# A change to a kernel

A Trainium2 kernel in raw Bass. Each change is traced through the code before it is run; then its result is given, and at the end why.

## The inputs

The reference program's inputs, by name, type and shape:

~~~text
L0_attn_x: float32 [1, 2048, 128]
L0_attn_Wq: float32 [128, 1024]
L0_attn_bq: float32 [1024]
L0_attn_Wk: float32 [128, 1024]
L0_attn_bk: float32 [1024]
L0_attn_Wv: float32 [128, 1024]
L0_attn_bv: float32 [1024]
L0_attn_Wo: float32 [1024, 128]
L0_attn_bo: float32 [128]
L0_ffn_ln1_w: float32 [128]
L0_ffn_ln2_w: float32 [128]
L0_ffn_Wq: float32 [128, 128]
L0_ffn_bq: float32 [128]
L0_ffn_Wk: float32 [128, 32]
L0_ffn_bk: float32 [32]
L0_ffn_Wv: float32 [128, 32]
L0_ffn_bv: float32 [32]
L0_ffn_qn_w: float32 [8]
L0_ffn_kn_w: float32 [8]
L0_ffn_Wg: float32 [8, 8]
L0_ffn_bg: float32 [8]
L0_ffn_Wo: float32 [128, 128]
L0_ffn_bo: float32 [128]
L0_ffn_Wr: float32 [128, 8]
L0_ffn_br: float32 [8]
L0_ffn_W1: float32 [8, 128, 512]
L0_ffn_b1: float32 [8, 512]
L0_ffn_W2: float32 [8, 256, 128]
L0_ffn_b2: float32 [8, 128]
L1_attn_norm_w: float32 [128]
L1_attn_in_proj_w: float32 [772, 128]
L1_attn_conv_w: float32 [256, 4]
L1_attn_conv_b: float32 [256]
L1_attn_A_log: float32 [4]
L1_attn_D: float32 [4]
L1_attn_dt_bias: float32 [4]
L1_attn_out_proj_w: float32 [128, 256]
L1_ffn_w1_w: float32 [512, 128]
L1_ffn_w1_s: float32 [512]
L1_ffn_w2_w: float32 [512, 128]
L1_ffn_w2_s: float32 [512]
L1_ffn_h1_w: float32 [512, 512]
L1_ffn_h1_s: float32 [512]
L1_ffn_h2_w: float32 [512, 512]
L1_ffn_h2_s: float32 [512]
L1_ffn_w3_w: float32 [128, 512]
L1_ffn_w3_s: float32 [128]
~~~

## The kernel

This version passes the check below. Parts that the changes do not touch are left out, as marked.

~~~python
from contextlib import ExitStack
import numpy as np
import concourse.bass as bass
import concourse.mybir as mybir
F32 = mybir.dt.float32
F32R = mybir.dt.float32r
I32, U32 = mybir.dt.int32, mybir.dt.uint32
BF16 = mybir.dt.bfloat16
ALU = mybir.AluOpType
ACT = mybir.ActivationFunctionType
X_AXIS = mybir.AxisListType.X
P = 128
T = 2048
D = 128
NT = T // P
TB = 512
NB = T // TB
TPB = TB // P
# ... lines 19 to 27 left out
DI, NH, PD = 256, 4, 64
KW = 4
MI = DI // P
FH = 512
FO = FH // P
# ... lines 33 to 48 left out
    def mark(self, instruction):
        instruction.then_inc(self.sem, 1)
        self.n += 1
        return self.n
    def settle(self):
        self.eng.wait_ge(self.sem, self.n)
    def alone(self, instruction):
        self.mark(instruction)
        self.settle()
def over(ap, n):
    return ap.unsqueeze(len(ap.shape)).broadcast_to(list(ap.shape) + [n])
def product(pe, dst, w, x, start, stop):
    (wh, wl), (xh, xl) = w, x
    pe.matmul(dst, wh, xh, start=start, stop=False)
    pe.matmul(dst, wh, xl, start=False, stop=False)
    return pe.matmul(dst, wl, xh, start=False, stop=stop)
def along(ap, n):
    return ap.unsqueeze(1).broadcast_to([ap.shape[0], n] + list(ap.shape[1:]))
def build(nc, io, out):
    ctx = ExitStack()
    with ctx:
# ... lines 70 to 73 left out
        res = sb("res", NT * D)[:, :].rearrange("p (i d) -> p i d", i=NT)
# ... lines 75 to 78 left out
        with ExitStack() as first_names:
            xn, xnT, row, r1, r2, r3 = (first_names.enter_context(nc.sbuf_tensor(name, [P, cols], F32))
                                    for name, cols in sizes)
        xnr, xnTr, rowr, r1r, r2r, r3r = (sb(name + "r", cols, F32R) for name, cols in sizes)
# ... lines 83 to 106 left out
        convw = row[:, 284:292].rearrange("p (m k) -> p m k", m=MI)
        convb = row[:, 292:294]
        d2 = row[:, 294:296]
# ... lines 110 to 125 left out
        khl = r2r[:, 19200:19712].rearrange("p (i g s r d) -> p i g s r d", i=TPB, g=NKV, s=2, r=2)
        khl_f = r2r[:, 19200:19712].bitcast(F32).rearrange("p (i g s r d) -> p i g s r d", i=TPB, g=NKV, s=2, r=2)
        keysT = r2r[:, 19712:20224]
# ... lines 129 to 140 left out
        kst = r2r[:, 0:8192].rearrange("p (g t) -> p g t", g=NKV)
        qst = r2r[:, 8192:16384].rearrange("p (g t) -> p g t", g=NKV)
# ... lines 143 to 171 left out
        h2 = [a[:, 0:D] for a in h2_rows]
        token_columns = [a[:, at:at + HOME * n].rearrange("p (i c) -> p i c", i=n)[:, :, D]
# ... lines 174 to 176 left out
        w1h, w1l = r1r[:, 0:4096], r2r[:, 16384:20480]
# ... lines 178 to 200 left out
        EARLY_TILES, LATE_TILES = slice(0, NT - TPB), slice(NT - TPB, NT)
# ... lines 202 to 205 left out
        ysb = r3[:, 0:SLOTS * D].rearrange("p (t d) -> p t d", t=SLOTS)
# ... lines 207 to 218 left out
        xsh, xsl = r1r[:, 8192:8192 + SLOTS * D], r1r[:, 11136:11136 + SLOTS * D]
        athf = r2[:, 13312:13824].rearrange("p (b f) -> p b f", b=2)
        xsf = r1[:, 8192:8192 + AHEAD * D]
        inp = r2[:, 0:772]
        owT = r2[:, 772:1028].rearrange("p (m d) -> p m d", m=MI)
# ... lines 224 to 228 left out
        f12f, f12hf, f12lf = r2[:, 1028:2052], r2r[:, 18500:19524], r2r[:, 1028:2052]
        fh1h = r1r[:, 4096:6144].rearrange("p (k o) -> p k o", k=FO)
        fh1l = r2r[:, 2052:4100].rearrange("p (k o) -> p k o", k=FO)
        fh2h = [xnTr[:, 0:512], xnTr[:, 512:1024], r2r[:, 19524:20036], rowr[:, 384:896]]
        fh2l = r2r[:, 4100:6148].rearrange("p (k o) -> p k o", k=FO)
        fah = r1r[:, 6144:8192].rearrange("p (k t) -> p k t", k=FO)
        fal = r2r[:, 6660:8708].rearrange("p (k t) -> p k t", k=FO)
        fbh = r2r[:, 14336:16384].rearrange("p (k t) -> p k t", k=FO)
        fbl = r2r[:, 8708:10756].rearrange("p (k t) -> p k t", k=FO)
        xnTh, xnTl = xnr[:, :], r2r[:, 12292:14340]
        FSPLIT = [(f12f, f12hf, f12lf)] + [(fh2[:, k, :], fh2h[k], fh2l[:, k, :]) for k in range(FO)] + [(fh1, fh1h, fh1l)]
        fa = r2[:, 6660:8708].rearrange("p (k t) -> p k t", k=FO)
        fb = r2[:, 8708:10756].rearrange("p (k t) -> p k t", k=FO)
        fth = r2[:, 10756:11780].rearrange("p (b t) -> p b t", b=2)
        PAD = KW - 1
        xsTh, xsTl = r2r[:, 6660:6660 + PAD + T], r2r[:, 8711:8711 + PAD + T]
        xs = r2[:, 10762:11786].rearrange("p (i d) -> p i d", i=2 * TPB)
        cdiag = r2[:, 14336:15360].rearrange("p (m k j) -> p m k j", m=MI, k=KW)
        ctap = r3[:, 7024:8048].rearrange("p (m k j) -> p m k j", m=MI, k=KW)
        ctaph, ctapl = (r2r[:, 14336 + a:15360 + a].rearrange("p (m k j) -> p m k j", m=MI, k=KW) for a in (0, 1024))
        inh = r3r[:, 9216:9732]
        wzh, wCh, wBh, wBdh = inh[:, 0:256], inh[:, 256:384], inh[:, 384:512], inh[:, 384:516]
        wzl, wCl, wBl, wBdl = (r2r[:, a:b] for a, b in ((0, 256), (512, 640), (640, 768), (640, 772)))
# ... lines 252 to 254 left out
        z2 = r1[:, 0:4096].rearrange("p (m t) -> p m t", m=MI)
        xc = r1[:, 8200:12296].rearrange("p (m t) -> p m t", m=MI)
        CT = r1[:, 12296:14344]
# ... lines 258 to 262 left out
        c0 = k0 + 1536
        fc = [r3[:, k0 + 512:k0 + 1024], r3[:, k0 + 1024:k0 + 1536], xnT[:, 1024:1536], xnT[:, 1536:2048]]
        av2 = r3[:, 2400:2528].rearrange("p (r i h) -> p r i h", r=2, i=NT)
        cum_hi, cum_hi_f = r2r[:, 20292:20420], r2r[:, 20292:20420].bitcast(F32)
        cum_parts = consts[:, 2 * P:3 * P]
        cum_rows = [r3r[:, 9760:10016].rearrange("p (h t) -> p h t", h=2),
                    r2r[:, 20036:20292].rearrange("p (h t) -> p h t", h=2)]
        chunk_row = rowr[:, 0:NT]
        head_row = row[:, 20:24]
# ... lines 272 to 280 stand in the diff
        yg = r3[:, c0 + 5632:c0 + 6144].rearrange("p (b m t) -> p b m t", b=2, m=MI)
        ps = ctx.enter_context(nc.psum_tensor("ps", [P, 8, 512], F32))
        vw_rows = nc.dram_tensor("summary_value_rows", (HEADS * NC, D), F32, kind="Internal").ap()
        hbuf = nc.dram_tensor("rows_by_expert", (ROWS, DT), F32, kind="Internal").ap()
        bias_dram = nc.dram_tensor("bias_parts", (3, 5 * E, P), BF16, kind="Internal").ap()
        tbuf = nc.dram_tensor("rows_by_token", (1 + T + SLOTS * P, D), F32, kind="Internal").ap()
        s_x = [sem(f"x_loaded{i}") for i in range(4)]
        s_const = sem("consts_loaded")
# ... lines 289 to 395 left out
        s_ce = sem("chunk_exponentials")
        s_cm = sem("chunk_operands_from_pool")
        s_cx = sem("chunk_operands_from_dve")
        s_cy = sem("chunk_outputs")
        s_cg = sem("chunk_gated")
        s_ch = sem("chunk_state_ready")
        s_co = sem("chunk_projected")
        s_ca = sem("chunk_added")
# ... lines 404 to 412 left out
        s_f4 = sem("ffn_down_products")
# ... lines 414 to 529 left out
        NCH = NT
# ... lines 531 to 544 left out
        def ffn_bank(what, b, o, part=0):
            return FFN_BANKS[what, b, o][part][0]
# ... lines 547 to 555 left out
        def _(sp):
# ... lines 557 to 574 left out
            for dst, name in ((bq0, "a_bq"), (bk0, "a_bk"), (bv0, "a_bv")):
                sp.dma_start(dst, io[name]).then_inc(s_w0, 16)
            sp.dma_start(cmask, io["cmask"]).then_inc(s_w0, 16)
            sp.dma_start(bo0_bc, io["a_bo"].broadcast_to([P, D])).then_inc(s_w0, 16)
# ... lines 579 to 581 left out
            for dst, name in ((wo, "f_Wo"), (wr, "f_Wr"), (ln2, "f_ln2"), (bgc, "f_bgc")):
                sp.dma_start(dst, io[name]).then_inc(s_wrest, 16)
            for dst, name, n in ((bo_bc, "f_bo", D), (br_bc, "f_br", E), (rank, "rank", E)):
                sp.dma_start(dst, io[name].broadcast_to([P, n])).then_inc(s_wrest, 16)
# ... lines 586 to 637 left out
            for q in range(3):
                at = slice(32 * q, 32 * q + E)
# ... lines 640 to 643 left out
            for dst, name in ((inp, "s_inT"), (f1, "g_w1T"), (f2, "g_w2T"),
                              (normw, "s_norm"), (convb, "s_convb"), (d2, "s_D"),
                              (w1s, "g_w1s"), (w2s, "g_w2s"), (h1s, "g_h1s"), (h2s, "g_h2s")):
                sp.dma_start(dst, io[name]).then_inc(s_l1w, 16)
            sp.dma_start(owT, io["s_outT"].rearrange("(m p) d -> p m d", p=P)).then_inc(s_l1w, 16)
            for dst, name in ((fh1, "g_h1T"), (fh2, "g_h2T"), (f3, "g_w3T")):
                sp.dma_start(dst, io[name].rearrange("(k p) o -> p k o", p=P)).then_inc(s_l1w, 16)
            for dst, name, n in ((dtb, "s_dtb", NH), (alog, "s_Alog", NH), (w3s_bc, "g_w3s", D)):
                sp.dma_start(dst, io[name].broadcast_to([P, n])).then_inc(s_l1w, 16)
# ... lines 653 to 662 left out
            for b in range(NB):
                sp.wait_ge(s_fin, b + 1)
                n = TPB if b < NB - 1 else TPB - 1
                sp.dma_start(out[TB * b:TB * b + P * n, :].rearrange("(i p) d -> p i d", p=P),
                             res[:, TPB * b:TPB * b + n, :]).then_inc(s_out, 16)
            sp.wait_ge(s_fin, NB + 1)
            sp.dma_start(out[T - P:T, :], res[:, NT - 1, :]).then_inc(s_out, 16)
            sp.wait_ge(s_out, 16 * (NB + 1))
        @block.gpsimd
        def _(pool):
# ... lines 673 to 680 left out
            pool.sem_inc(s_vp, 1)
            pool.wait_ge(s_const, 16)
            at = slice(0, 32)
            step.alone(pool.tensor_copy(selk[at].rearrange("p (j y) -> p j y", j=REP), along(ident[at, at], REP)))
            pool.sem_inc(s_sel, 1)
# ... lines 686 to 720 left out
            for i in range(NT - TPB, NT):
                rows_scattered(i)
                pool.sem_inc(s_pace, 1)
# ... lines 724 to 728 left out
            pool.memset(hst, 0.0).then_inc(s_ch, 1)
            for b in range(NB):
                pool.wait_ge(s_xn2, TPB * (b + 1))
                blk = slice(TPB * b, TPB * b + TPB)
                pool.tensor_tensor(res[:, blk, :], res[:, blk, :], xn[:, blk, :], ALU.add).then_inc(s_xnd, 1)
# ... lines 734 to 737 left out
            for i in range(NCH):
                b = i % 2
                if i >= 2:
                    pool.wait_ge(s_cy, i - 1)
# ... lines 742 to 753 stand in the diff
            def block_roots(b):
                at = slice(TPB * b, TPB * b + TPB)
                act.wait_ge(s_var, 2 * b + 1)
                act.activation(sd[:, at], mv[:, at, 1], ACT.Sqrt, bias=LN_EPS).then_inc(s_sd, 1)
# ... lines 758 to 778 left out
            act.activation(warm[:, 1:2], warm[:, 0:1], ACT.Exp)
# ... lines 780 to 788 left out
            def first_slots_copied(n):
                act.wait_ge(s_exT, n // 2 + 1)
                cols_ = slice(2 * P * n, min(2 * P * n + 2 * P, AHEAD * P))
# ... lines 792 to 805 left out
            def first_rows_copied(t):
                act.wait_ge(s_dn, t + 1)
                at = P * (t % 2)
                act.activation(ysb[:, t, :], ps[:, 6, at:at + D], ACT.Copy).then_inc(s_yev, 1)
            for k in range(LAST_STEP + 1):
                for n in (2 * k, 2 * k + 1):
# ... lines 812 to 817 left out
                    act.activation(probs[:, n % PBUFS, :, :], ps[:, b:b + 2, :], ACT.Exp
                                   ).then_inc(s_exp, 1)
                if k in SUMM_EXP:
# ... lines 821 to 823 left out
                    act.activation(blk, blk, ACT.Exp).then_inc(s_ex, 1)
# ... lines 825 to 858 left out
            for step_ in range(AHEAD, SLOTS + 2):
# ... lines 860 to 864 left out
                if step_ >= AHEAD + 2:
                    t = step_ - 2
                    act.wait_ge(s_dn, t + 1)
                    act.activation(ysb[:, t, :], ps[:, 6 + t % 2, 0:D], ACT.Copy).then_inc(s_yev, 1)
# ... lines 869 to 891 left out
            def tokens_read(b):
                for k in range(2):
                    act.wait_ge(s_pj, proj_done(f"D{k}", b))
                    act.activation(btd[:, TPB * b + 2 * k:TPB * b + 2 * k + 2, :],
                                   ps[:, proj_bank(f"D{k}", b), 0:264].rearrange("p (i c) -> p i c", c=132), ACT.Copy
                                   ).then_inc(s_pja, 1)
            def states_read(b):
                for what, dst in (("C", CT), ("B", BT)):
                    act.wait_ge(s_pj, proj_done(what, b))
                    act.activation(dst[:, b * TB:b * TB + TB], ps[:, proj_bank(what, b), :], ACT.Copy
                                   ).then_inc(s_pja, 1)
            def z_gates(b):
                for k in range(2):
                    act.wait_ge(s_pj, proj_done(f"z{k}", b))
                    act.activation(z2[:, k, b * TB:b * TB + TB], ps[:, proj_bank(f"z{k}", b), :], ACT.Silu
                                   ).then_inc(s_z2, 1)
            def convolved(b):
                for m in range(MI):
                    act.wait_ge(s_pj, proj_done(f"c{m}", b))
                    act.activation(xc[:, m, b * TB:b * TB + TB], ps[:, proj_bank(f"c{m}", b), :], ACT.Silu,
                                   bias=convb[:, m:m + 1]).then_inc(s_cvr, 1)
            def xn_high(b):
                act.wait_ge(s_pj, proj_done("T", b))
                act.wait_ge(s_xnd, b + 1)
                act.activation(xnTh[:, b * TB:b * TB + TB], ps[:, proj_bank("T", b), :], ACT.Copy
# ... lines 917 to 935 left out
            act.activation(ea, alog, ACT.Exp).then_inc(s_dtb, 1)
            act.activation(dl, dl, ACT.Exp).then_inc(s_dtb, 1)
# ... lines 938 to 941 left out
            def up_tanh(b, o):
# ... lines 943 to 946 left out
                act.activation(fth[:, n % 2, :], ps[:, ffn_bank("UP", b, o), :], ACT.Tanh, scale=w1sh[:, o:o + 1]
# ... lines 948 to 953 left out
            def middle_gelu(b, o):
# ... lines 955 to 958 left out
                act.activation(fb[:, o, :], ps[:, ffn_bank("MID1", b, o), :], ACT.Gelu, scale=h1s[:, o:o + 1]
# ... lines 960 to 962 left out
            def last_gelu(b, o):
                act.wait_ge(s_f3, FO * b + o + 1)
                if b:
                    act.wait_ge(s_f4, b)
                act.activation(fc[o], ps[:, ffn_bank("MID2", b, o), :], ACT.Gelu, scale=h2s[:, o:o + 1]
                               ).then_inc(s_fg3, 1)
            def decays(i):
                b = i % 2
                act.wait_ge(s_cd, NH * (i + 1))
# ... lines 972 to 980 stand in the diff
            for o in range(1, FO):
                up_tanh(0, o)
                gated_high(0, o - 1)
            for b in range(NB):
# ... lines 985 to 999 left out
        def _(pe):
# ... lines 1001 to 1038 left out
            def first_slots_transposed(tiles_of):
                pe.wait_ge(s_hse, 16 * AHEAD)
                for t in tiles_of:
                    at = P * (t % 4)
                    m = pe.transpose(ps[:, 0, at:at + P], hs_[:, t, 0:D], ident)
                m.then_inc(s_exT, 1)
            expert_of = {}
            def first_up(t):
                e = expert_of[t] = pe.value_load(expert_i[0:1, t:t + 1], min_val=0, max_val=E - 1)
                dst = ps[:, 2 + t % 2, :]
# ... lines 1049 to 1051 left out
                pe.matmul(dst, pick[0:STACK, t:t + 1].broadcast_to([STACK, P]), biases[:, 0:2 * HID],
                          start=True, stop=False)
                pe.matmul(dst, xsf[:, P * t:P * t + P], w1f[:, bass.ds(e * (2 * HID), 2 * HID)],
# ... lines 1055 to 1063 left out
            def first_down(t):
                e = expert_of[t]
                dst = ps[:, 6, P * (t % 2):P * (t % 2) + D]
# ... lines 1067 to 1069 left out
                pe.matmul(dst, pick[0:STACK, t:t + 1].broadcast_to([STACK, P]), biases[:, 2 * HID:],
                          start=True, stop=False)
                for c in range(FC):
                    m = pe.matmul(dst, athf[:, t % 2, P * c:P * c + P], w2f[:, bass.ds(e * (FC * D) + c * D, D)],
# ... lines 1074 to 1280 left out
            for step_ in range(AHEAD, SLOTS + 2):
                if step_ < SLOTS:
# ... lines 1283 to 1285 left out
                    dst = ps[:, 2 + t % 2, :]
                    x = slice(P * t, P * t + P)
                    pe.wait_ge(s_xsl, (t - AHEAD) // GROUP + 1)
                    pe.wait_ge(s_moea, t - 1)
                    pe.matmul(dst, pick[0:STACK, t:t + 1].broadcast_to([STACK, P]), biases[:, 0:2 * HID],
                              start=True, stop=False)
                    pe.matmul(dst, xsh[:, x], w1h[:, cols_], start=False, stop=False)
                    pe.matmul(dst, xsh[:, x], w1l[:, cols_], start=False, stop=False)
                    pe.matmul(dst, xsl[:, x], w1h[:, cols_], start=False, stop=True).then_inc(s_up, 1)
# ... lines 1295 to 1297 left out
                if step_ >= AHEAD + 2:
                    t = step_ - 2
                    e = expert_of[t]
                    dst = ps[:, 6 + t % 2, 0:D]
                    pe.wait_ge(s_amh, t + 1)
                    pe.wait_ge(s_yev, t - 1)
                    pe.matmul(dst, pick[0:STACK, t:t + 1].broadcast_to([STACK, P]), biases[:, 2 * HID:],
                              start=True, stop=False)
                    for c in range(FC):
                        m = pe.matmul(dst, athf[:, t % 2, P * c:P * c + P], w2f[:, bass.ds(e * (FC * D) + c * D, D)],
                                      start=False, stop=(c == FC - 1))
                    m.then_inc(s_dn, 1)
                if AHEAD + 1 <= step_ <= SLOTS:
# ... lines 1311 to 1314 left out
                    else:
                        pe.wait_ge(s_amh, AHEAD)
                        pe.wait_ge(s_tap, MI)
# ... lines 1318 to 1327 left out
            pe.wait_ge(s_tap, MI + 2)
            pe.wait_ge(s_flo, FO + 3)
            def bank_free(unit):
                for bank, before in FFN_BANKS[unit]:
                    if before is None:
                        continue
# ... lines 1334 to 1342 left out
            def up(b, o):
                bank_free(("UP", b, o))
                x = (xnTh[:, b * TB:b * TB + TB], xnTl[:, b * TB:b * TB + TB])
                for i in range(2):
                    cols_ = slice(FH * i + P * o, FH * i + P * o + P)
                    m = product(pe, ps[:, ffn_bank("UP", b, o, i), :], (f12hf[:, cols_], f12lf[:, cols_]), x,
                                start=True, stop=True)
                m.then_inc(s_fu, 1)
            for what, b in PROJ:
# ... lines 1352 to 1387 left out
                elif what in ("z0", "z1"):
                    cols_ = slice(P * int(what[1]), P * int(what[1]) + P)
                    product(pe, ps[:, bank, :], (wzh[:, cols_], wzl[:, cols_]), x, start=True, stop=True
                            ).then_inc(s_pj, 1)
                elif what in ("c0", "c1"):
                    m_ = int(what[1])
                    for k in range(KW):
                        at = slice(b * TB + k, b * TB + k + TB)
                        m = product(pe, ps[:, bank, :], (ctaph[:, m_, k, :], ctapl[:, m_, k, :]),
# ... lines 1397 to 1403 left out
                else:
                    pe.wait_ge(s_av, 1)
                    pe.matmul(ps[:, bank, 0:NT * NH], tri, av.rearrange("p i h -> p (i h)"), start=True, stop=True)
                    pe.matmul(ps[:, bank, P:2 * P], av2.rearrange("p r i h -> p (r i h)"), tri, start=True, stop=True
                              ).then_inc(s_pj, 1)
            def middle(b, o):
                bank_free(("MID1", b, o))
                out_cols = slice(P * o, P * o + P)
                if not b:
                    pe.wait_ge(s_fh1, FO)
                for k in range(FO):
                    pe.wait_ge(s_fal, FO * b + k + 1)
                    m = product(pe, ps[:, ffn_bank("MID1", b, o), :], (fh1h[:, k, out_cols], fh1l[:, k, out_cols]),
                                (fah[:, k, :], fal[:, k, :]), start=(k == 0), stop=(k == FO - 1))
                m.then_inc(s_f2, 1)
            def last(b, o):
                bank_free(("MID2", b, o))
                out_cols = slice(P * o, P * o + P)
                for k in range(FO):
                    pe.wait_ge(s_fbl, FO * b + k + 1)
                    m = product(pe, ps[:, ffn_bank("MID2", b, o), :], (fh2h[k][:, out_cols], fh2l[:, k, out_cols]),
                                (fbh[:, k, :], fbl[:, k, :]), start=(k == 0), stop=(k == FO - 1))
                m.then_inc(s_f3, 1)
            def down(b):
                bank_free(("DOWN", b, 0))
                pe.wait_ge(s_fg3, FO * (b + 1))
                for i in range(TPB):
                    joined = TPB * b + i == NCH - 1
                    dst = ps[:, 3, 0:D] if joined else ps[:, ffn_bank("DOWN", b, 0), P * i:P * i + P]
                    if joined:
                        pe.wait_ge(s_ca, NCH - 1)
                    for k in range(FO):
                        m = pe.matmul(dst, fc[k][:, P * i:P * i + P], f3[:, k, :], start=(k == 0),
                                      stop=(k == FO - 1 and not joined))
                    if TPB * b + i == NCH - 2:
                        m.then_inc(s_f4, 1)
                if b == NB - 1:
                    pe.wait_ge(s_cg, NCH)
                    for m_ in range(MI):
                        m = pe.matmul(dst, yg[:, (NCH - 1) % 2, m_, :], owT[:, m_, :], start=False, stop=(m_ == MI - 1))
                m.then_inc(s_f4, 1)
            def chunk(i):
                if i:
                    pe.wait_ge(s_cx, 2 * i)
                    pe.wait_ge(s_ce, 2 * i)
                toks = slice(P * i, P * i + P)
                pe.matmul(ps[:, 0, 0:P], BT[:, toks], CT[:, toks], start=True, stop=True)
                for m_ in range(MI):
                    pe.transpose(ps[:, 0, P + P * m_:2 * P + P * m_], xc[:, m_, toks], ident)
                for half in range(2):
                    m = pe.matmul(ps[:, 1, 2 * P * half:2 * P * half + 2 * P].rearrange("p (h t) -> p h t", h=2),
                                  chunk_row[:, i:i + 1].broadcast_to([P, P]), cum_rows[half], start=True, stop=True)
# ... lines 1456 to 1469 stand in the diff
                              start=True, stop=True).then_inc(s_cst, 1)
            def projected(i):
                pe.wait_ge(s_cg, i + 1)
                if i:
                    pe.wait_ge(s_ca, i)
                for m_ in range(MI):
                    m = pe.matmul(ps[:, 3, 0:D], yg[:, i % 2, m_, :], owT[:, m_, :],
                                  start=(m_ == 0), stop=(m_ == MI - 1))
                m.then_inc(s_co, 1)
            def chunk_units(s):
                if s % 2:
                    state(s // 2)
                    if s // 2 + 1 < NCH:
                        chunk(s // 2 + 1)
                elif s:
                    projected(s // 2 - 1)
            pe.wait_ge(s_cvr, 2 * NB)
            for o in range(1, FO):
                up(0, o)
            pe.wait_ge(s_pja, len(READ_BY_ACT))
            pe.wait_ge(s_pjv, len(READ_BY_DVE))
            pe.wait_ge(s_cumr, 2)
            chunk(0)
# ... lines 1493 to 1509 left out
        def _(dve):
            step = Steps(dve, s_v)
            def statistics(b):
                dve.wait_ge(s_x[b], 16)
                for i in range(TPB * b, TPB * b + TPB):
                    step.mark(dve.bn_stats(stats[:, i, :], res[:, i, :]))
# ... lines 1516 to 1519 left out
            def normed(b):
                at = slice(TPB * b, TPB * b + TPB)
                dve.wait_ge(s_sd, 2 * b + 1)
                step.alone(dve.reciprocal(rstd[:, at], sd[:, at]))
                for i in range(TPB * b, TPB * b + TPB):
                    dve.tensor_scalar(xn[:, i, :], res[:, i, :], mv[:, i, 0:1], rstd[:, i:i + 1],
# ... lines 1526 to 1528 left out
            def scales(b):
                at = slice(TPB * b, TPB * b + TPB)
# ... lines 1531 to 1560 left out
            def values_placed(b):
# ... lines 1562 to 1567 left out
                dve.sem_inc(s_vp, 1)
# ... lines 1569 to 1580 left out
            def keys_split(b, pieces=range(2)):
                flat = rot.rearrange("p i h d -> p (i h) d")
                if 0 in pieces:
# ... lines 1584 to 1586 left out
                    step.alone(dve.tensor_tensor(flat, flat, over(inverse_, QD), ALU.mult))
# ... lines 1588 to 1596 left out
                dve.sem_inc(s_ksplit, 1)
            def split(b):
# ... lines 1599 to 1603 left out
                dve.sem_inc(s_split, 1)
# ... lines 1605 to 1662 left out
            def tokens_of_slots(tiles_of):
                at = slice(tiles_of.start, tiles_of.stop)
                step.alone(dve.scalar_tensor_tensor(lead_t[:, at], hs_[:, at, D], 0.0, unused[:, at], ALU.is_equal, ALU.mult))
                dve.tensor_tensor(token_u[:, at], lead_t[:, at], hs_[:, at, D], ALU.add).then_inc(s_tok, 1)
# ... lines 1667 to 1740 left out
            def bias_split(piece):
                if not piece:
                    step.alone(dve.memset(biases, 0.0))
                    dve.sem_inc(s_biasz, 1)
                    return
                rest = bias_rows if piece == 1 else bias_rest
                for q in (range(0, 1), range(1, 3))[piece - 1]:
# ... lines 1748 to 1751 left out
                    dve.sem_inc(s_bpart, 1)
# ... lines 1753 to 1787 left out
            def taps_on_diagonals(m):
# ... lines 1789 to 1792 left out
                if m == MI - 1:
                    dve.sem_inc(s_diag, 1)
# ... lines 1795 to 1813 left out
            for _, kind, n in events:
# ... lines 1815 to 1820 left out
                if kind == 2:
# ... lines 1822 to 1827 left out
                    dve.tensor_tensor(by_head(pr[:, n % 2], n), blk, over(total, w), ALU.mult).then_inc(s_pr, 1)
# ... lines 1829 to 1877 left out
                if kind == 11:
                    rows_scaled(range(2 * n, 2 * n + 2))
                    if 2 * n + 2 == NT - TPB:
                        dve.sem_inc(s_h2, 1)
# ... lines 1882 to 1905 left out
                if what == "SCORE":
# ... lines 1907 to 1911 left out
                    dve.tensor_tensor(blk, by_tile(bank, u), along(g0[:, :, 0:w], count), ALU.add).then_inc(s_mr, 1)
# ... lines 1913 to 1917 left out
                    dve.tensor_tensor(heads, heads, over(largest, w), ALU.subtract).then_inc(s_sub, 1)
# ... lines 1919 to 1924 left out
                elif what == "QKV":
# ... lines 1926 to 1930 left out
                    dve.sem_inc(s_mr, 1)
                elif what == "KEYS":
                    dve.wait_ge(s_krep, key_rows(which - 1))
                    step.alone(dve.tensor_copy(keysT, bank))
                    dve.sem_inc(s_kc, 1)
                    dve.sem_inc(s_mr, 1)
# ... lines 1937 to 1939 left out
                elif what == "KV":
                    dve.wait_ge(s_pad, 2)
                    for src, bias_, bd, scale in ((0, bk0, kbd, HD ** -0.5), (256, bv0, vbd, 1.0)):
# ... lines 1943 to 1948 left out
                        dve.sem_inc(s_kbd, 1)
                    dve.sem_inc(s_mr, 1)
                elif what in ("GMAT", "G0", "VW"):
                    dst = {"GMAT": gmat, "G0": g0, "VW": vw}[what]
                    dve.tensor_copy(dst.rearrange("p a b -> p (a b)"), bank).then_inc(s_mr, 1)
                    if what == "VW":
                        dve.memset(zeros, 0.0).then_inc(s_blank, 1)
                elif what == "ATT":
# ... lines 1957 to 1971 left out
                    dve.sem_inc(s_mr, 1)
                elif what == "WO":
                    blk = xn[:, TPB * which:TPB * which + TPB, :]
                    dve.tensor_tensor(blk, blk, bank.rearrange("p (i d) -> p i d", d=D), ALU.add).then_inc(s_mr, 1)
# ... lines 1976 to 1986 left out
                    if which == NB - 1:
                        dve.sem_inc(s_var, 1)
                elif what in ("OT", "XT"):
                    dve.tensor_copy(oT, bank).then_inc(s_mr, 1)
                elif what == "BIAS":
                    step.alone(dve.tensor_copy(bias_rows[0:4 * E, :], bank[0:4 * E, 0:P]))
                    dve.sem_inc(s_mr, 1)
                elif what == "COUNT":
# ... lines 1995 to 1997 left out
                    dve.sem_inc(s_mr, 1)
# ... lines 1999 to 2007 left out
            dve.sem_inc(s_h2, 1)
# ... lines 2009 to 2051 left out
            def scales_prepared():
                step.mark(dve.tensor_reduce(row_sums, ident.rearrange("p (q h) -> p q h", h=NH), X_AXIS, ALU.add))
                step.mark(dve.tensor_reduce(head_row, ident.rearrange("p (q h) -> p h q", h=NH), X_AXIS, ALU.add))
                step.mark(dve.tensor_tensor(f3, f3, along(w3s_bc, FO), ALU.mult))
# ... lines 2056 to 2059 left out
            def residual_added(q):
                blk = slice(TPB * q, TPB * q + TPB)
                step.mark(dve.tensor_tensor(res[:, blk, :], res[:, blk, :], xn[:, blk, :], ALU.add))
            def input_low():
                dve.wait_ge(s_inh, 2)
                step.mark(dve.tensor_tensor(wzl, inp[:, 0:256], wzh, ALU.subtract))
                step.mark(dve.tensor_tensor(r2r[:, 512:772], inp[:, 512:772], inh[:, 256:516], ALU.subtract))
                step.settle()
                dve.sem_inc(s_inp, 1)
# ... lines 2069 to 2079 left out
            for m in range(MI):
                taps_scaled(m)
            for step_ in range(AHEAD, SLOTS + 1):
# ... lines 2083 to 2093 left out
                if step_ in (AHEAD + 7, AHEAD + 8):
                    dve.wait_ge(s_tap, MI)
# ... lines 2096 to 2103 left out
            def normalised(q):
                dve.wait_ge(s_yg[q], 16)
                blk = slice(TPB * q, TPB * q + TPB)
                step.alone(dve.tensor_tensor(res[:, blk, :], res[:, blk, :], tg[:, blk, :], ALU.add))
                for i in range(TPB * q, TPB * q + TPB):
                    step.mark(dve.bn_stats(stats[:, i, :], res[:, i, :]))
# ... lines 2110 to 2121 left out
                for i in range(TPB):
                    t = TPB * q + i
                    dve.tensor_scalar(xs[:, TPB * (q % 2) + i, :], res[:, t, :], mv[:, t, 0:1], inverse[:, q, 1, i:i + 1],
                                      ALU.subtract, ALU.mult).then_inc(s_xs, 1)
            def xs_low(b):
                dve.wait_ge(s_xsTh, b + 1)
                at = slice(PAD + b * TB, PAD + b * TB + TB)
                dve.tensor_tensor(xsTl[:, at], ps[:, proj_bank("XS", b), :], xsTh[:, at], ALU.subtract
                                  ).then_inc(s_pjv, 1)
            def centred(b):
                for t in range(TPB * b, TPB * b + TPB):
                    dve.tensor_scalar(xn[:, t, :], res[:, t, :], mv[:, t, 0:1], inverse[:, b, 0, t % TPB:t % TPB + 1],
                                      ALU.subtract, ALU.mult).then_inc(s_xn2, 1)
            def xn_low(b):
                dve.wait_ge(s_xnTh, b + 1)
                toks = slice(b * TB, b * TB + TB)
                dve.tensor_tensor(xnTl[:, toks], ps[:, proj_bank("T", b), :], xnTh[:, toks], ALU.subtract
                                  ).then_inc(s_pjv, 1)
            def up_gated(b, o):
# ... lines 2141 to 2144 left out
                dve.scalar_tensor_tensor(fa[:, o, :], fth[:, n % 2, :], 1.0, ps[:, ffn_bank("UP", b, o), :],
                                         ALU.add, ALU.mult).then_inc(s_fm, 1)
                dve.wait_ge(s_fm, n + 1)
                dve.scalar_tensor_tensor(fa[:, o, :], fa[:, o, :], s12[:, o:o + 1],
                                         ps[:, ffn_bank("UP", b, o, 1), :], ALU.mult, ALU.mult).then_inc(s_fg, 1)
# ... lines 2150 to 2156 left out
            step.alone(dve.tensor_tensor(du, btd[:, :, P:P + NH], along(dtb, NT), ALU.add))
# ... lines 2158 to 2165 left out
            step.alone(dve.scalar_tensor_tensor(av, dt, -1.0, along(ea, NT), ALU.mult, ALU.mult))
            dve.tensor_copy(av2, along(av.rearrange("p i h -> p (i h)"), 2).rearrange(
# ... lines 2168 to 2179 left out
            step.mark(dve.tensor_copy(cums, bank[:, 0:NT * NH].rearrange("p (i h) -> p i h", i=NT)))
# ... lines 2181 to 2186 left out
            for half in range(2):
                dve.tensor_tensor(cum_rows[half], along(cum_parts, 2), over(head_row[:, 2 * half:2 * half + 2], P),
# ... lines 2189 to 2193 left out
            def middle_low(b, o):
                dve.wait_ge(s_fbh, FO * b + o + 1)
                dve.tensor_tensor(fbl[:, o, :], fb[:, o, :], fbh[:, o, :], ALU.subtract).then_inc(s_fbl, 1)
            def chunk_started(i):
# ... lines 2198 to 2204 stand in the diff
                                      0.0, ALU.subtract, ALU.min).then_inc(s_cd, 1)
                dve.tensor_tensor(gm[:, b, :], ps[:, 0, 0:P], tri, ALU.mult).then_inc(s_cx, 1)
                step.mark(dve.tensor_tensor(dtx[:, b], ps[:, 0, P:P + DI].rearrange("p (h d) -> p h d", h=NH),
                                            over(dt_f[:, NH * i:NH * i + NH], PD), ALU.mult))
            def weighted(i):
                b = i % 2
                step.settle()
                if i == NCH - 1:
                    dve.sem_inc(s_cx, 1)
                    return
                dve.wait_ge(s_ce, 2 * i + 1)
                dve.tensor_tensor(dtw[:, b], dtx[:, b], over(ed[:, b, :, P - 1], PD), ALU.mult).then_inc(s_cx, 1)
            def state_carried(i):
                b = i % 2
# ... lines 2219 to 2227 stand in the diff
                    step.mark(dve.scalar_tensor_tensor(yg[:, b, m_, :], xc[:, m_, P * i:P * i + P], d2[:, m_:m_ + 1],
                                                       ps[:, 2, P * m_:P * m_ + P], ALU.mult, ALU.add))
                step.settle()
# ... lines 2231 to 2236 stand in the diff
                dve.tensor_tensor(res[:, i, :], res[:, i, :], ps[:, 3, 0:D], ALU.add).then_inc(s_ca, 1)
            def down_added(b):
                dve.wait_ge(s_f4, b + 1)
                dve.wait_ge(s_ca, TPB * b + TPB - 1)
                n = TPB if b < NB - 1 else TPB - 1
                blk = res[:, TPB * b:TPB * b + n, :]
                dve.tensor_tensor(blk, blk, ps[:, ffn_bank("DOWN", b, 0), 0:D * n].rearrange("p (i d) -> p i d", i=n),
                                  ALU.add).then_inc(s_fr, 1)
                dve.wait_ge(s_fr, b + 1)
            def finished(b):
                dve.wait_ge(s_ca, TPB * (b + 1))
                dve.sem_inc(s_fin, 1)
            for o in range(1, FO):
                if o > 1:
                    up_gated(0, o)
                gated_low(0, o - 1)
            for b in range(NB):
                for o in range(2 * FO):
                    s = SLOT(b, o)
                    if o == 0:
                        gated_low(b, FO - 1)
                    elif o <= FO:
                        middle_low(b, o - 1)
                    elif b < NB - 1:
                        gated_low(b + 1, o - FO - 1)
                    if s % 2:
                        if s >= 3:
                            chunk_added(s // 2 - 1)
                        if o == 1 and b:
                            finished(b - 1)
                    elif o == 0:
                        chunk_started(s // 2)
                        if b:
                            state_carried(s // 2 - 1)
                        weighted(s // 2)
                        if b:
# ... lines 2273 to 2276 left out
                        weighted(s // 2)
                    if o >= FO and b < NB - 1:
                        up_gated(b + 1, o - FO)
            state_carried(NCH - 1)
            down_added(NB - 1)
            dve.sem_inc(s_fin, 1)
            dve.wait_ge(s_f4, NB + 1)
            dve.tensor_tensor(res[:, NT - 1, :], res[:, NT - 1, :], ps[:, 3, 0:D],
                              ALU.add).then_inc(s_fin, 1)
def kernel(**inputs):
    import concourse.bacc as bacc
    from concourse.bass_utils import run_bass_kernel_spmd
    f = {k: np.asarray(v) for k, v in inputs.items()}
    row_ = lambda a: a.reshape(1, -1)
    cols = lambda a, n: a.reshape(n, P).T
# ... lines 2292 to 2295 left out
    arrays = {
# ... lines 2297 to 2310 left out
        "s_inT": np.concatenate([inT[:, 0:2 * DI], inT[:, 2 * DI + P:2 * DI + 2 * P],
                                 inT[:, 2 * DI:2 * DI + P], inT[:, 2 * DI + 2 * P:]], axis=1),
        "s_convw": f["L1_attn_conv_w"].reshape(MI, P, KW).transpose(1, 0, 2).reshape(P, -1),
        "s_convb": cols(f["L1_attn_conv_b"], MI),
        "s_D": np.repeat(f["L1_attn_D"], PD).reshape(MI, P).T,
# ... lines 2316 to 2337 left out
    out = nc.dram_tensor("out", (T, D), F32, kind="ExternalOutput").ap()
    build(nc, io, out)
    r = run_bass_kernel_spmd(nc, [{f"in_{k}": a for k, a in arrays.items()}], core_ids=[0])
    return r.results[0]["out"].reshape(1, T, D)
~~~

## The check

Each version is built for the chip and then run in the instruction-level simulator with its race detector on. The run must end, and the outputs must be finite and agree with the reference within bounds. A version can fail by a data race, a semaphore race, a deadlock, NaN or inf, wrong values, a read of memory that it has not written, or a refusal by the build. The simulator fills memory that was never written with NaN and refuses most reads of bytes that still belong to an earlier tile. The race detector takes semaphore waits and drains, with what follows from them, as order. Queue order serves between TensorE's matmuls and transposes, except in the row-tile case below; on another engine it does not order a compute instruction's write after an earlier compute instruction's read, whatever the distance. It also counts as data races, when nothing orders them, two engines on one PSUM bank and 32-partition quadrant, reads included; two matmuls from different row tiles of one tiling mode into one bank and quadrant; and two Pool instructions in which different Q7 cores both read or both write the same 16 partitions, the cores being counted from each operand's start partition. A wait on an engine's compute instruction covers its earlier compute instructions. Most reads of SBUF or PSUM bytes last written under another tensor's name are refused, padding included.

## Change 1, to the kernel above

~~~diff
--- before.py
+++ after.py
@@ -272,9 +272,10 @@
         row_sums = row[:, 32:64]
         gm = r3[:, c0:c0 + 256].rearrange("p (b t) -> p b t", b=2)
         ed = r3[:, c0 + 256:c0 + 1280].rearrange("p (b h t) -> p b h t", b=2, h=NH)
-        ec = r3[:, c0 + 1280:c0 + 2304].rearrange("p (b h t) -> p b h t", b=2, h=NH)
+        ec = r3[:, c0 + 1280:c0 + 1792].rearrange("p (b m t) -> p b m t", b=2, m=MI)
+        elast = r3[:, c0 + 1792:c0 + 1800].rearrange("p (b h) -> p b h", b=2)
         mm = r3[:, c0 + 2304:c0 + 3328].rearrange("p (b h t) -> p b h t", b=2, h=NH)
-        cs = r3[:, c0 + 3328:c0 + 4352].rearrange("p (b h t) -> p b h t", b=2, h=NH)
+        carried = r3[:, c0 + 3328:c0 + 3584].rearrange("p (m t) -> p m t", m=MI)
         dtx = r3[:, c0 + 4352:c0 + 4864].rearrange("p (b h d) -> p b h d", b=2, h=NH)
         dtw = r3[:, c0 + 4864:c0 + 5376].rearrange("p (b h d) -> p b h d", b=2, h=NH)
         hst = r3[:, c0 + 5376:c0 + 5632].rearrange("p (h d) -> p h d", h=NH)
@@ -742,12 +743,6 @@
                 pool.wait_ge(s_ce, 2 * i + 1)
                 pool.wait_ge(s_cx, 2 * i + 1)
                 pool.tensor_tensor(mm[:, b], ed[:, b], along(gm[:, b, :], NH), ALU.mult).then_inc(s_cm, 1)
-                pool.wait_ge(s_ce, 2 * i + 2)
-                if not i:
-                    pool.sem_inc(s_cm, 1)
-                    continue
-                pool.tensor_tensor(cs[:, b], ec[:, b], along(CT[:, P * i:P * i + P], NH), ALU.mult
-                                   ).then_inc(s_cm, 1)
         @block.scalar
         def _(act):
             step = Steps(act, s_a)
@@ -972,9 +967,15 @@
                 act.activation(ed[:, b], ed[:, b], ACT.Exp).then_inc(s_ce, 1)
                 act.wait_ge(s_c1, i + 1)
                 if i >= 2:
-                    act.wait_ge(s_cm, 2 * (i - 1))
                     act.wait_ge(s_ch, i)
-                act.activation(ec[:, b], ps[:, 1, :].rearrange("p (h t) -> p h t", h=NH), ACT.Exp).then_inc(s_ce, 1)
+                sums_ = ps[:, 1, :].rearrange("p (m r t) -> p m r t", m=MI, r=2)
+                if i:
+                    for r in range(2):
+                        rows_ = slice(PD * r, PD * r + PD)
+                        m = act.activation(ec[rows_, b], sums_[rows_, :, r, :], ACT.Exp)
+                if i < NCH - 1:
+                    m = act.activation(elast[:, b], sums_[:, :, :, P - 1].rearrange("p m r -> p (m r)"), ACT.Exp)
+                m.then_inc(s_ce, 1)
             up_tanh(0, 0)
             xn_high(2)
             xn_high(3)
@@ -1456,14 +1457,17 @@
                 m.then_inc(s_c1, 1)
             def state(i):
                 b = i % 2
-                pe.wait_ge(s_cm, 2 * i + 2)
+                pe.wait_ge(s_ch, i + 1)
+                if i:
+                    for m_ in range(MI):
+                        pe.matmul(ps[:, 3, P + P * m_:2 * P + P * m_],
+                                  hst[:, 2 * m_:2 * m_ + 2, :].rearrange("p h d -> p (h d)"),
+                                  CT[:, P * i:P * i + P], start=True, stop=True)
+                pe.wait_ge(s_cm, i + 1)
                 pe.wait_ge(s_cx, 2 * i + 2)
-                pe.wait_ge(s_ch, i + 1)
                 for h in range(NH):
                     dst = ps[PD * (h % 2):PD * (h % 2) + PD, 2, P * (h // 2):P * (h // 2) + P]
-                    m = pe.matmul(dst, dtx[:, b, h, :], mm[:, b, h, :], start=True, stop=(i == 0))
-                    if i:
-                        m = pe.matmul(dst, hst[:, h, :], cs[:, b, h, :], start=False, stop=True)
+                    m = pe.matmul(dst, dtx[:, b, h, :], mm[:, b, h, :], start=True, stop=True)
                 m.then_inc(s_cy, 1)
                 if i < NCH - 1:
                     pe.matmul(ps[:, 2, DI:2 * DI], btd[:, i, 0:P], dtw[:, b].rearrange("p h d -> p (h d)"),
@@ -2198,7 +2202,7 @@
                 b = i % 2
                 dve.wait_ge(s_c1, i + 1)
                 if i >= 2:
-                    dve.wait_ge(s_cm, 2 * (i - 1))
+                    dve.wait_ge(s_cm, i - 1)
                     dve.wait_ge(s_cst, i - 1)
                 for h in range(NH):
                     dve.tensor_scalar(ed[:, b, h, :], ps[:, 1, P * h:P * h + P], cums_f[:, NH * i + h:NH * i + h + 1],
@@ -2219,9 +2223,13 @@
                 if i < NCH - 1:
                     dve.wait_ge(s_cst, i + 1)
                     dve.wait_ge(s_ce, 2 * i + 2)
-                    step.mark(dve.tensor_tensor(hst, hst, over(ec[:, b, :, P - 1], PD), ALU.mult))
+                    step.mark(dve.tensor_tensor(hst, hst, over(elast[:, b, :], PD), ALU.mult))
                 else:
                     dve.wait_ge(s_cy, NCH)
+                    dve.wait_ge(s_ce, 2 * i + 2)
+                if i:
+                    step.mark(dve.tensor_tensor(carried, ps[:, 3, P:P + DI].rearrange("p (m t) -> p m t", m=MI),
+                                                ec[:, b], ALU.mult))
                 if i >= 2:
                     dve.wait_ge(s_co, i - 1)
                 for m_ in range(MI):
@@ -2231,6 +2239,8 @@
                 if i < NCH - 1:
                     dve.tensor_tensor(hst, hst, ps[:, 2, DI:2 * DI].rearrange("p (h d) -> p h d", h=NH), ALU.add
                                       ).then_inc(s_ch, 1)
+                if i:
+                    step.alone(dve.tensor_tensor(yg[:, b], yg[:, b], carried, ALU.add))
                 dve.tensor_tensor(yg[:, b], yg[:, b], z2[:, :, P * i:P * i + P], ALU.mult).then_inc(s_cg, 1)
             def chunk_added(i):
                 dve.wait_ge(s_co, i + 1)
~~~

### Trace

1. Hunks, in the diff's order.
 - Views in `r3`: `ec` shrinks to [P, 2, MI, 128], `elast` [P, 2, NH] is new, `cs` is gone, and `carried` [P, MI, 128] takes the first 256 columns of the old `cs`.
 - Pool: the `cs` product and its `s_ce` wait are removed, so `s_cm` rises once per chunk.
 - ACT `decays`: the `s_cm` wait is removed. The single exponential becomes two half-partition ones into `ec` (i > 0) plus one into `elast` (i < 15). Bank 1 is read, and `s_ce` rises on the last.
 - PE `state`: two matmuls of `hst` by `CT` into bank 3, columns 128 to 383, after `s_ch`. The waits become `s_cm >= i + 1` and `s_cx >= 2i + 2`. The accumulation into bank 2 becomes one matmul per head.
 - DVE `chunk_started`: `s_cm >= i - 1`.
 - DVE `state_carried`: `hst` is scaled by `elast`, `carried` = bank 3 × `ec`, and there is an extra `s_ce` wait at the last chunk.
 - DVE: `yg += carried` before the gate.

2. Space and names. `ec` spans c0+1280 to c0+1792, `elast` c0+1792 to c0+1800, and `carried` c0+3328 to c0+3584. All lie inside the ranges `ec` and `cs` had before, and all are views of the same tensor `r3`, so no tensor name changes. `mm` at c0+2304 and `dtx` at c0+4352 stay clear.

3. Pool counts. The loop gives `s_cm` = 1 after chunk 0, 2 after chunk 1 and 16 after chunk 15. `state(i)` asks for i+1, which is 1, 8 and 16 at i = 0, 7 and 15. `chunk_started(2)` asks for 1, so `mm(0)` has finished reading `ed` and `gm` in slot 0. The old 2(i−1) meant the same chunk. The removed Pool wait `s_ce >= 2i+2` protected only `ec`. These counts agree on the printed lines.

4. ACT trips. For i = 0 the loop over r is skipped and `m` is the `elast` instruction. For i = 7 there are two `ec` halves and then `elast`. For i = 15 `m` is the second half. `m` is always bound, so `s_ce` still reaches 2i+2. The halves start at partitions 0 and 64. `sums_` has free dims m, r, t with heads h = 2m + r; rows 0 to 63 take r = 0 and rows 64 to 127 take r = 1. That matches the layout of an output whose partitions are (r, d) and whose bank column block is m. The matmul with `hst[:, 2m:2m+2, :]` gives exactly that layout, so the values are right.

5. Can ACT overwrite `ec` or `elast` while DVE still reads it? The second write to a slot is at i = 2. ACT waits `s_ch >= 2`, met by the `hst` add of `state_carried(0)`. Generally `s_ch >= i` names `state_carried(i-2)`, where the `carried` product and the `elast` scaling are marked before the printed `step.settle()`, and the `hst` add that raises `s_ch` follows. Both reads are finished.

6. Does DVE read `carried` before it lands? `step.mark` on the product is followed by `step.settle()`, and the later `yg` add is `step.alone`, which settles before the gating multiply. The next overwrite of `carried` follows that settle on the same engine. Ordered by semaphore, not merely by queue.

7. `hst` against PE. `state(i)` now reads `hst` under `s_ch >= i + 1`. Its scaling in `state_carried(i)` waits `s_cst >= i + 1`, raised by a later PE instruction of the same `state(i)`. A wait on that instruction covers the earlier ones. At i = 15 `hst` is not written. The `carried` read of bank 3 also lies behind `s_cst >= i + 1`, or `s_cy >= 16` at the last chunk, and both are later than the two matmuls.

8. Bank 3: who else uses it? `projected(i)` writes `ps[:, 3, 0:D]`, and DVE `chunk_added(i)` reads those columns in `dve.tensor_tensor(res[:, i, :], res[:, i, :], ps[:, 3, 0:D], ALU.add).then_inc(s_ca, 1)`. Before the change every printed reuse of it had a guard: `projected(i)` waits `s_ca >= i` and the joined `down` waits `NCH - 1`. The new matmuls have only `pe.wait_ge(s_ch, i + 1)` directly ahead of them. Is `chunk_added(i-1)` finished by then?

9. First trips by slot. `chunk_units` on PE: s = 1 runs `state(0)` and `chunk(1)`, s = 2 runs `projected(0)`, s = 3 runs `state(1)`. DVE: s = 2 runs `state_carried(0)` and `weighted(1)`, and s = 3 runs `chunk_added(0)` (`s // 2 - 1` = 0).
 - `state_carried(0)` raises `s_ch` from 1 to 2 with its `hst` add, then raises `s_cg` to 1.
 - `projected(0)` waits `s_cg >= 1`, writes bank 3 columns 0 to 127, and raises `s_co` to 1. It takes no `s_ca` wait because i = 0.
 - `state(1)` waits `s_ch >= 2`, already true, and writes bank 3 columns 128 to 383.
 - `chunk_added(0)` waits `s_co >= 1` and reads bank 3 columns 0 to 127.
 Both of the last two become possible after `projected(0)`. Neither waits for the other: the `s_ca` rise to 1 is first asked for by `projected(1)` in slot 4, after `state(1)`.

10. Could another wait close it? The waits that follow in `state(1)`, `s_cm >= 2` and `s_cx >= 4`, stand after the bank 3 matmuls, and `s_cx` = 4 comes from `weighted(1)` in DVE slot 2, before `chunk_added(0)`. The last semaphore rise from DVE before the read is `middle_low(0, 2)` (`s_fbl` = 3); the next after it is in slot 4, `middle_low(0, 3)`. The PE slot loop and the `bank_free` waits are left out. No printed wait ahead of `state(1)` names a DVE event as late as `chunk_added(0)`; `middle(0, o)` asks for `s_fal`, whose last block-0 rise is in DVE slot 0.

11. Do disjoint columns excuse it? The Trainium skill on PSUM says a TensorE write and a VectorE read collide on the same bank and 32-partition quadrant even at disjoint columns, that the hardware does not arbitrate, and that colliding reads return wrong data. Both accesses cover all 128 partitions, so all four quadrants of bank 3 overlap.

12. Middle and last trips. At s = 15, `state(7)` waits `s_ch >= 8`, raised by `state_carried(6)` in DVE slot 14, while `chunk_added(6)` reads in DVE slot 15. At s = 31, `state(15)` waits `s_ch >= 16` from slot 30 while `chunk_added(14)` runs in slot 31. The pattern repeats at every chunk from 1 on. The reverse neighbour is closed: `projected(i)` waits `s_cg >= i + 1`, raised after the `carried` read of bank 3.

13. Remaining places. The new PE operands are fp32, 128×128, and 128 columns wide, so each output fits one bank. DVE's `carried` product has one PSUM input. The `start=True` of the new matmuls clears only written bits, and the previous `projected` group is already complete. No wait cycle appears: `hst` and `CT` are ready without anything `state(i)` produces.

14. Weighing. Arithmetic, layouts, counters and the new SBUF views hold. The one fault is bank 3: `state(i)` writes it unordered with the DVE read in `chunk_added(i-1)`, on every chunk from 1 and first at `state(1)`. The forecast is that the race detector reports a PSUM bank conflict between a PE matmul and the DVE add. The left-out PE loop is the only residue of doubt.

Verdict before the run: it fails with a data race (chance of passing: 5 in 100).

### Result

The version failed with a data race.

~~~text
PsumBankConflict: PSUM bank conflict (core 0): DVE READ(ps) and the earlier PE WRITE(ps) both use PSUM bank 3, partitions 0-31, and nothing orders them: the earlier instruction is PE instruction #2249 and engine DVE is only synchronized with PE instructions through #2235.
Prior Instruction I-6515 :  PE Matmult out=[dt.float32@ps_set+1792:[[4096, 128], [1, 128]]] in=[dt.float32@r1_set+12424:[[14400, 128], [1, 128]], dt.float32@r3_set+9088:[[10080, 128], [1, 128]]] start_tensor_calc=True stop_tensor_calc=True tile_size=(128, 128) tile_position=(0, 0) 
Current Instruction I-8922 : DVE TensorTensor wait:S[chunk_projected]>=1 out=[dt.float32@res_set:[[2048, 128], [1, 128]]] in=[dt.float32@res_set:[[2048, 128], [1, 128]], dt.float32@ps_set+1536:[[4096, 128], [1, 128]]] op=AluOpType.add  update:S[chunk_added]++1
~~~

## Trying a fix

Steps 8 to 12 found this fault: DVE's read at `ps_set+1536` with `wait:S[chunk_projected]>=1` is `chunk_added(0)`, and PE #2249 at `+1792` is the second new matmul of `state(1)`. DVE is synchronized with PE only through #2235. A repair needs `s_ca >= i` ahead of those matmuls. The same slip stands in `down(NB - 1)`, where the joined product enters bank 3 unordered with the `carried` read at chunk 15.

~~~diff
--- before.py
+++ after.py
@@ -1434,4 +1434,5 @@
                     if joined:
                         pe.wait_ge(s_ca, NCH - 1)
+                        pe.wait_ge(s_cg, NCH)
                     for k in range(FO):
                         m = pe.matmul(dst, fc[k][:, P * i:P * i + P], f3[:, k, :], start=(k == 0),
@@ -1460,4 +1461,5 @@
                 pe.wait_ge(s_ch, i + 1)
                 if i:
+                    pe.wait_ge(s_ca, i)
                     for m_ in range(MI):
                         pe.matmul(ps[:, 3, P + P * m_:2 * P + P * m_],
~~~

`chunk_added(i-1)` raises `s_ca` to i, so its read precedes the new matmuls. `s_cg >= 16` follows the last `carried` read and needs nothing from `down(NB - 1)`. The new risk is a deadlock through the left-out PE loop. `chunk_added(i-1)` needs `projected(i-1)`, one slot before `state(i)`, and FFN products that likely stand ahead of `state(i)`. A pass is likely. Chance of passing: 88 in 100.

The patched version passed the check.

The pass confirms that the two waits close what the check reports and that no deadlock follows in the left-out PE loop, which the forecast had to guess at; a chip run was not made. The patch cures the fault and keeps the change. It gives up the overlap of `state(i)` with `chunk_added(i-1)`, and of the joined products with the last gating. The second wait was not tested alone. The later `pe.wait_ge(s_cg, NCH)` in `down` now repeats it.

## Why change 1 failed

The rule comes from the check and from the Trainium skill's PSUM page: two engines on one bank and quadrant need an order, disjoint columns included. Before the change the printed writers of bank 3 at this stage, `projected` after its first trip and the joined group of `down`, stood behind `s_ca` waits; the new matmuls of `state(i)` had none. That page says colliding reads mostly return wrong data, so a chip is exposed; not run.

The trace in hindsight. The forecast was right, and steps 8 to 11 decided it. There are two slips. Step 5 says "The second write to a slot is at i = 2". That holds for `elast`; `ec` is written only if i > 0, so its slot 0 is first written at i = 2 and second at i = 4, its slot 1 at 1 and 3. The `s_ch` wait still closes it. Step 12's "The reverse neighbour is closed" covers only `projected`: the joined group of `down` writes bank 3 after `pe.wait_ge(s_ca, NCH - 1)` but before `pe.wait_ge(s_cg, NCH)`, and no printed wait orders it after the `carried` read in `state_carried(NCH - 1)`. So "The one fault" in step 14 likely misses a second one of the same kind; the failing run stopped before it, and the patched version puts an `s_cg` wait ahead of that group. Steps 9, 10 and 12 rest on the unprinted slot function, PE loop and `bank_free` waits. The failing run settles chunk 1 only, so "The pattern repeats at every chunk from 1 on" in step 12 remains likely, not shown by a run.

To carry over. When a new matmul is placed in unused columns of a PSUM bank, list every other engine's access to that bank and quadrant and find the wait that orders the new write with each, since disjoint columns do not separate them.
